# A change to a kernel

A Trainium2 kernel in raw Bass. Each change is traced through the code before it is run; then its result is given, and at the end why.

## The inputs

From the reference program:

~~~python
kernel_name = 'mk_decoder_postln_d1_seqx_r4_aee5e3'
~~~

The reference program's inputs, by name, type and shape:

~~~text
x: float32 [8, 256, 256]
ctx_1024: float32 [8, 256, 256]
L0_attn_A_log: float32 [256, 16]
L0_attn_W_B: float32 [16, 256]
L0_attn_W_C: float32 [256, 16]
L0_attn_D_skip: float32 [256]
L0_attn_log_dt: float32 [256]
L0_attn_W_in: float32 [512, 256]
L0_attn_b_in: float32 [512]
L0_attn_W_out: float32 [256, 256]
L0_attn_b_out: float32 [256]
L0_attn_ln_g: float32 [256]
L0_attn_ln_b: float32 [256]
L0_xattn_igate_w: float32 [8, 768]
L0_xattn_igate_b: float32 [8]
L0_xattn_fgate_w: float32 [8, 768]
L0_xattn_fgate_b: float32 [8]
L0_xattn_norm_w: float32 [256]
L0_ffn_gate_w: float32 [6, 256]
L0_ffn_gate_b: float32 [6]
L0_ffn_ew1: float32 [6, 256, 256]
L0_ffn_ew2: float32 [6, 256, 256]
L0_ffn_ew3: float32 [6, 256, 256]
L0_ffn_fc1: float32 [256, 256]
L0_ffn_fc2: float32 [256, 256]
L0_ffn_fc3: float32 [256, 256]
~~~

## The kernel

This version passes the check below. Parts that the changes do not touch are left out, as marked.

~~~python
import math
import concourse.bass as bass
from concourse import mybir
F32 = mybir.dt.float32
F32R = mybir.dt.float32r
BF16 = mybir.dt.bfloat16
I32 = mybir.dt.int32
ALU = mybir.AluOpType
ACT = mybir.ActivationFunctionType
X = mybir.AxisListType.X
P = 128
B, S, D = 8, 256, 256
T = B * S // P
KC = D // P
NG = 4
GT = T // NG
GN = GT * P
NS = 16
NH, DH = 8, 32
HG = P // DH
DV = DH + 1
NE = 6
EPS = 1e-5
LOG_FLOOR = -math.log(1e-8)
QK_SCALE = DH ** -0.5
MASKED = -1e30
C_LOGDT, C_DSKIP, C_BIN, C_LNG, C_LNB, C_ALOG, C_GB = 0, 2, 4, 8, 10, 12, 44
N_COLS = 46
def build(nc, x, ctx, ctx_t, cols, rows, win_t, wb_t, wc_t, wout_t, gates_t, moe_w, router_t, out):
    class Region:
        def __init__(self, start):
            self.at = start
        def __call__(self, name, shape, dt=F32):
            size = int(np_prod(shape[1:])) * (2 if dt == BF16 else 4)
            t = nc.alloc_sbuf_tensor_at(name, shape, dt, offset=self.at)
            self.at += (size + 31) // 32 * 32
            return t
    def np_prod(xs):
        n = 1
        for v in xs:
            n *= v
        return n
    keep = Region((nc.sbuf_base + 31) // 32 * 32)
    x_tm = keep("x_tm", [P, T, D])
    x1 = keep("x1", [P, T, D])
    xq_t = keep("xq_t", [P, KC, B * S])
    acc = keep("acc", [P, T, D])
# ... lines 48 to 51 left out
    ident = keep("ident", [P, P])
# ... lines 53 to 59 left out
    pow_e = keep("pow_e", [P, 16])
# ... lines 61 to 70 left out
    stats = keep("stats", [P, T, 6])
    mv = keep("mv", [P, T, 2])
    rstd = keep("rstd", [P, T])
# ... lines 74 to 142 left out
    fa = rr_("fa", [P, S])
# ... lines 144 to 149 left out
    mx = rr_("mx", [P, S])
    nmx = rr_("nmx", [P, S])
# ... lines 152 to 156 left out
    gm = rr_("gm", [P, 2, S], F32R)
# ... lines 158 to 187 left out
    ps = nc.alloc_psum_tensor("ps", [P, 8, 512], F32)
    apad = nc.dram_tensor("apad", [NS, 3 * P], F32).ap()
    gd = nc.dram_tensor("gd", [2, B, NH, S], F32).ap()
    md = nc.dram_tensor("md", [2, B, NH, NH, S], F32).ap()
    names = {}
    def sem(name):
        assert name not in names
        names[name] = nc.alloc_semaphore(name)
        return names[name]
    def wait(eng, s, n):
        if not isinstance(n, int) or n > 0:
            eng.wait_ge(s, n)
# ... lines 200 to 220 left out
    lns = [{k: sem(f"{k}_{i}") for k in ("stats", "aggr", "vareps", "rstd", "normed", "turned", "hi", "lo")}
           for i in range(2)]
# ... lines 223 to 229 left out
    s_gc, s_gs, s_gt, s_fa, s_fe, s_fl, s_em, s_e1, s_wx, s_gh, s_gl, s_tt, s_tok, s_gmd = (
        sem(n) for n in ("gates_copied", "gates_ordered", "gates_turned", "f_abs", "f_exp", "f_ln", "exp_neg_max",
                         "carry_weight", "key_weight", "gm_hi", "gm_lo", "rows_turned", "rows_copied", "gm_stored"))
    s_row_step = sem("row_step")
# ... lines 234 to 236 left out
     s_hw, s_r2) = (
# ... lines 238 to 250 left out
    U = 4 * (NE + 1)
    def tile_ps(bank, k):
        return ps[:, bank, k * P:(k + 1) * P]
    def gate_ps(t):
        return ps[:, 6, t * 2 * NH:(t + 1) * 2 * NH]
    block_cm = nc.Block()
    with block_cm as block:
        @block.sync
        def _(sp):
# ... lines 260 to 282 left out
            def load_k(i, b):
                for h in range(HG):
                    sp.dma_start(kbd[i][h * DH:(h + 1) * DH, :, h, :], cxv[:, :, h, bass.ds(b * S, S)])\
                        .then_inc(s_in[i], 16)
            def load_ctx_q(i, b):
                sp.dma_start(ctb[i][:], ctv[:, bass.ds(b * 2, 2), :]).then_inc(s_in[i], 16)
                sp.dma_start(qb[i][:], xq_t[:, :, bass.ds(b * S, S)]).then_inc(s_in[i], 16)
            def load_gates(i, b):
                sp.dma_start(decl[i][0:2 * NH, :].bitcast(F32),
                             bass.AP(gd.tensor, b * (NH * S), [[B * NH * S, 2], [S, NH], [1, S]])).then_inc(s_in[i], 16)
                sp.dma_start(decr[i][2 * NH:, :, :].rearrange("p h n -> p (h n)").bitcast(F32),
                             bass.AP(md.tensor, b * (NH * NH * S),
                                     [[B * NH * NH * S, 2], [NH * S, NH], [1, NH * S]])).then_inc(s_in[i], 16)
# ... lines 296 to 305 left out
                        .then_inc(s_oneh, 16)
            sp.wait_ge(s_yl, KC * NG)
            sp.wait_ge(s_o, 2 * NG)
            sp.wait_ge(s_q, KC * NG)
            for i in range(2):
                load_ctx_q(i, i)
            sp.wait_ge(s_gh, 2)
            sp.wait_ge(s_gl, 2)
            sp.dma_start(gd.rearrange("a b h n -> (a b h) n"), gm[:, 0, :].bitcast(F32)).then_inc(s_gmd, 16)
            sp.dma_start(bass.AP(md.tensor, 0, [[NH * NH * S, 2 * B], [NH * S + S, NH], [1, S]]),
                         gm[:, 1, :].bitcast(F32)).then_inc(s_gmd, 16)
            sp.wait_ge(s_gmd, 32)
            for i in range(2):
                load_gates(i, i)
            with sp.Fori(0, B // 2 - 1) as it:
                for i in range(2):
                    b = it * 2 + (i + 2)
                    sp.wait_ge(s_num, it * 8 + (i * 4 + 2))
                    load_k(i, b)
                    load_ctx_q(i, b)
# ... lines 326 to 330 left out
            for n in range(NG):
                sp.wait_ge(s_fout, GT * (n + 1))
                sp.dma_start(ov[:, n * GT:(n + 1) * GT, :], acc[:, n * GT:(n + 1) * GT, :]).then_inc(s_store, 16)
            sp.wait_ge(s_store, 16 * NG)
        @block.gpsimd
        def _(pool):
# ... lines 337 to 349 left out
            def rsqrt(eps_sem, n, lo, hi, src, done):
                pool.wait_ge(eps_sem, n)
                gp.tensor_tensor(src[:, lo:hi], src[:, lo:hi], pow_e[:, 0:hi - lo], ALU.pow).then_inc(done, 1)
# ... lines 353 to 392 left out
            def root_and_shift(n):
                rsqrt(s_ve1, n + 1, n * GT, (n + 1) * GT, rstd, s_rs1)
                pool.wait_ge(s_rs1, n + 1)
                gs = slice(n * GT, (n + 1) * GT)
                pool.wait_ge(s_neg, n + 1)
                gp.tensor_tensor(shift[:, gs], shift[:, gs], rstd[:, gs], ALU.mult).then_inc(s_shift, 1)
# ... lines 399 to 417 left out
            def values(b, i):
                pool.wait_ge(s_vm, b + 1)
                gp.tensor_tensor(vb[i][:, :, :, 0:DH],
                                 ctb[i][:, :, :].rearrange("p c (h d) -> p c h d", h=NH),
                                 vmean[:, :, :].unsqueeze(3).broadcast_to([P, 2, NH, DH]),
                                 ALU.subtract).then_inc(s_vb, 1)
                pool.wait_ge(s_vb, b + 1)
                wait(pool, s_st, b)
                gp.tensor_tensor(wv[:], vb[i][:, 0, :, :],
                                 tok[:, 3, bass.ds(b * NH, NH)].unsqueeze(2).broadcast_to([P, NH, DV]),
                                 ALU.mult).then_inc(s_wv, 1)
            def head_root(b):
                pool.wait_ge(s_var_step, b * 3 + 3)
                gp.tensor_tensor(rsd[:].rearrange("p a h -> p (a h)"), var[:].rearrange("p a h -> p (a h)"),
                                 pow_e[:, 0:2 * NH], ALU.pow).then_inc(s_rsd, 1)
            def residual(b):
                pool.wait_ge(s_hn, b + 1)
                hnv = hn[:].rearrange("p a h d -> p a (h d)")
                gp.tensor_tensor(hnv, hnv, norm_w_row.unsqueeze(1).broadcast_to([P, 2, D]), ALU.mult)\
                    .then_inc(s_hw, 1)
                pool.wait_ge(s_hw, b + 1)
                gp.tensor_tensor(x_tm[:, bass.ds(b * 2, 2), :], hnv, x1[:, bass.ds(b * 2, 2), :],
                                 ALU.add).then_inc(s_r2, 1)
            values(0, 0)
            values(1, 1)
            def pool_step(b, i, last=False):
                head_root(b - 1)
                if not last:
                    values(b + 1, 1 - i)
                residual(b - 1)
            with pool.Fori(0, B // 2 - 1) as it:
                pool_step(it * 2 + 1, 1)
                pool_step(it * 2 + 2, 0)
            pool_step(B - 1, 1, last=True)
            for n in range(2):
                rsqrt(lns[1]["vareps"], n + 1, n * GT, (n + 1) * GT, rstd, lns[1]["rstd"])
            head_root(B - 1)
            rsqrt(lns[1]["vareps"], 3, 2 * GT, 3 * GT, rstd, lns[1]["rstd"])
            residual(B - 1)
            rsqrt(lns[1]["vareps"], 4, 3 * GT, 4 * GT, rstd, lns[1]["rstd"])
            for u in range(U):
                e, n = divmod(u, 4)
                for f in range(KC):
                    pool.wait_ge(s_hh, KC * u + f + 1)
                    wait(pool, s_yr, 2 * (u - 1))
                    gp.tensor_tensor(hl[u % 2][:, f, :], hbuf[:, f, :], hh[u % 2][:, f, :].bitcast(F32),
                                     ALU.subtract).then_inc(s_hl, 1)
                if n == 1 and e < NE:
                    wait(pool, s_yr, 2 * 4 * e)
                    split_expert(pool, gp, nc, raw, wh, wl, s_raw, s_wh, s_wl, e + 1)
                if e == NE and n >= 1:
# ... lines 469 to 471 left out
        def _(act):
            sc = nc.scalar
            act.wait_ge(s_col, 16)
            sc.activation(dt[:], col[:, C_LOGDT:C_LOGDT + KC], ACT.Exp).then_inc(s_edt, 1)
            act.wait_ge(s_decay_step, 1)
            sc.activation(log_a[:], log_a[:], ACT.Exp).then_inc(s_ea, 1)
            act.wait_ge(s_decay_step, 4)
            sc.activation(half_pow[:, :, :, 1], log_a[:], ACT.Exp, scale=float(P)).then_inc(s_p128, 1)
            def powers(q):
                act.wait_ge(s_dmul, q + 1)
                v = decay_pow[:, 4 * q:4 * q + 4, :, :]
                sc.activation(v, v, ACT.Exp).then_inc(s_dexp, 1)
            def hi_parts(ln, n, first_bank, after=None):
                for c in range(KC):
                    act.wait_ge(ln["turned"], KC * n + c + 1)
                    sc.activation(xh[:, c, n * GN:(n + 1) * GN], ps[:, first_bank + c, :], ACT.Copy)\
                        .then_inc(ln["hi"], 1)
            def x_proj(n):
                for j in range(KC):
                    act.wait_ge(s_proj, KC * n + j + 1)
                    act.wait_ge(s_bin2, 1)
                    sc.activation(xq_t[:, j, n * GN:(n + 1) * GN], ps[:, 2 + j, :], ACT.Identity,
                                  bias=b_in2[:, j:j + 1]).then_inc(s_projc, 1)
            def gate_z(n, c):
                act.wait_ge(s_zp, KC * n + c + 1)
                sc.activation(z_t[:, c, n * GN:(n + 1) * GN], ps[:, 4 + c, :], ACT.Silu,
                              bias=b_in2[:, KC + c:KC + c + 1]).then_inc(s_zc, 1)
# ... lines 499 to 538 left out
            for n in range(NG + 2):
                if n < NG:
                    for c in range(KC):
                        act.wait_ge(s_y, KC * n + c + 1)
                        wait(act, s_o, 2 * (n - 1))
                        sc.activation(yh[n % 2][:, c, :], ybuf[n % 2][:, c, :], ACT.Copy).then_inc(s_yh, 1)
                if n >= 2:
                    act.wait_ge(s_shift, n - 1)
                    for t in range((n - 2) * GT, (n - 1) * GT):
                        sc.activation(x1[:, t, :], x_tm[:, t, :], ACT.Identity, bias=shift[:, t:t + 1],
                                      scale=rstd[:, t:t + 1]).then_inc(s_x1, 1)
                    for c in range(KC):
                        act.wait_ge(s_x1t, KC * (n - 2) + c + 1)
                        sc.activation(xq_t[:, c, (n - 2) * GN:(n - 1) * GN], ps[:, c, :], ACT.Copy).then_inc(s_q, 1)
            act.wait_ge(s_g, NG)
            sc.activation(small[:].rearrange("p t g -> p (t g)"), ps[:, 6, 0:T * 2 * NH], ACT.Copy)\
                .then_inc(s_gc, 1)
            act.wait_ge(s_gt, 1)
            sc.activation(fa[:], ps[:, 7, S:2 * S], ACT.Abs, bias=col[:, C_GB + 1:C_GB + 2]).then_inc(s_fa, 1)
            act.wait_ge(s_fa, 1)
            sc.activation(fe[:], fa[:], ACT.Exp, scale=-1.0).then_inc(s_fe, 1)
            act.wait_ge(s_fe, 1)
            sc.activation(fl[:], fe[:], ACT.Ln, bias=1.0).then_inc(s_fl, 1)
            act.wait_ge(s_row_step, 6)
            sc.activation(wx[:], g[:, 0:P], ACT.Exp, bias=nr127[:, 0:1]).then_inc(s_wx, 1)
            act.wait_ge(s_row_step, 5)
            sc.activation(e1[:], mx[:, P:S], ACT.Exp, scale=-1.0, bias=mx[:, P - 1:P]).then_inc(s_e1, 1)
            act.wait_ge(s_row_step, 8)
            sc.activation(em[:], mld[:], ACT.Exp, scale=-1.0).then_inc(s_em, 1)
            def act_step(b, i, first=False):
                def decay(gi):
                    g_ = b * 4 + gi
                    act.wait_ge(s_sc, g_ + 1)
                    wait(act, s_c, g_ - 1)
                    sc.activation(dec[:, gi % 2, :, :].rearrange("p h s -> p (h s)"), ps[:, gi % 2, :],
                                  ACT.Exp).then_inc(s_dec, 1)
                decay(0)
                decay(1)
                if not first:
                    square(b - 1, 1 - i)
                decay(2)
                decay(3)
                act.wait_ge(s_num, b * 4 + 2)
                sc.activation(nm[i][:, 0, :, :].rearrange("p h d -> p (h d)"), ps[:, 4, 0:NH * DV],
                              ACT.Copy).then_inc(s_n0, 1)
            def square(b, i):
                act.wait_ge(s_n0, b + 1)
                act.wait_ge(s_n1, b + 1)
                sc.activation(sq[:], nm[i][:, :, :, 0:DH], ACT.Square).then_inc(s_sq, 1)
            act_step(0, 0, first=True)
            with act.Fori(0, B // 2 - 1) as it:
                act_step(it * 2 + 1, 1)
                act_step(it * 2 + 2, 0)
            act_step(B - 1, 1)
            hi_parts(lns[1], 0, 6)
            square(B - 1, 1)
            def silu(u):
                for f in range(KC):
                    act.wait_ge(s_ab, KC * u + f + 1)
                    wait(act, s_h, KC * (u - 1) + f + 1)
                    sc.activation(sil[:, f, :], ps[:, 2 * f, :], ACT.Silu).then_inc(s_sil, 1)
                    act.wait_ge(s_h, KC * u + f + 1)
                    wait(act, s_yr, 2 * (u - 1))
                    sc.activation(hh[u % 2][:, f, :], hbuf[:, f, :], ACT.Copy).then_inc(s_hh, 1)
            hi_parts(lns[1], 1, 4)
            silu(0)
            hi_parts(lns[1], 2, 6)
            hi_parts(lns[1], 3, 6)
            for u in range(1, U):
                silu(u)
                if u == 3:
                    for n in range(NG):
                        act.wait_ge(s_lg, n + 1)
                        sc.activation(lgt[:, n * GN:(n + 1) * GN], ps[0:NE, 6 + n % 2, :], ACT.Copy)\
                            .then_inc(s_lgc, 1)
                elif u == 4:
                    act.wait_ge(s_gate, 1)
                    sc.activation(pe_[:], lg[:], ACT.Exp, scale=-1.0).then_inc(s_pexp, 1)
        @block.vector
        def _(dve):
            v = nc.vector
            def moments(n, src, sems, negate=False):
                st, ag, ve, rs_ = sems
                for t in range(n * GT, (n + 1) * GT):
                    v.bn_stats(stats[:, t, :], src[:, t, :]).then_inc(st, 1)
                for t in range(n * GT, (n + 1) * GT):
                    dve.wait_ge(st, t + 1)
                    v.bn_aggr(mv[:, t, :], stats[:, t, :]).then_inc(ag, 1)
                dve.wait_ge(ag, (n + 1) * GT)
                if negate:
                    v.tensor_scalar(shift[:, n * GT:(n + 1) * GT], mv[:, n * GT:(n + 1) * GT, 0], -1.0, None, ALU.mult)\
                        .then_inc(s_neg, 1)
                v.tensor_scalar(rstd[:, n * GT:(n + 1) * GT], mv[:, n * GT:(n + 1) * GT, 1], EPS, None,
                                ALU.add).then_inc(ve, 1)
            def normalise(n, src, sems, done_norm, dst):
                dve.wait_ge(sems[3], n + 1)
                for t in range(n * GT, (n + 1) * GT):
                    v.tensor_scalar(dst(t), src[:, t, :], mv[:, t, 0:1], rstd[:, t:t + 1],
                                    ALU.subtract, ALU.mult).then_inc(done_norm, 1)
            def stats_of(n, src, sems, done_norm, dst):
                moments(n, src, sems)
                normalise(n, src, sems, done_norm, dst)
# ... lines 641 to 656 left out
            def exponents(q):
                dims = [P, 4, KC, P]
                v.tensor_tensor(decay_pow[:, 4 * q:4 * q + 4, :, :],
                                tsteps[:].unsqueeze(1).unsqueeze(1).broadcast_to(dims),
                                log_a[:, :, 4 * q:4 * q + 4].rearrange("p c s -> p s c").unsqueeze(3)
                                .broadcast_to(dims), ALU.mult).then_inc(s_dmul, 1)
            def lo_parts(ln, n, first_bank):
                for c in range(KC):
                    dve.wait_ge(ln["hi"], KC * n + c + 1)
                    v.tensor_tensor(xl[:, c, n * GN:(n + 1) * GN], ps[:, first_bank + c, :],
                                    xh[:, c, n * GN:(n + 1) * GN].bitcast(F32), ALU.subtract)\
                        .then_inc(ln["lo"], 1)
            ln = lns[0]
            ln1_sems = (ln["stats"], ln["aggr"], ln["vareps"], ln["rstd"])
            def moments1(n):
                dve.wait_ge(s_x[n], 16)
                moments(n, x_tm, ln1_sems)
            def normalise1(n):
                normalise(n, x_tm, ln1_sems, ln["normed"], lambda t: x1[:, t, :])
# ... lines 676 to 720 left out
            for n in range(NG + 1):
# ... lines 722 to 733 left out
                if n >= 1:
                    m = n - 1
                    dve.wait_ge(s_x2b, m + 1)
                    for k in range(2):
                        dve.wait_ge(s_o, 2 * m + k + 1)
                        xt = x_tm[:, m * GT + 2 * k:m * GT + 2 * k + 2, :].rearrange("p t d -> p (t d)")
                        v.scalar_tensor_tensor(xt, xt, 2.0, ps[:, 2 + k, :], ALU.mult, ALU.add).then_inc(s_r, 1)
                    dve.wait_ge(s_r, 2 * n)
                    moments(m, x_tm, r1_sems, negate=True)
            dve.wait_ge(s_gc, 1)
            gv = small[:].rearrange("p (b c) (i h) -> p c i b h", c=2, i=2)
            for c in range(2):
                for dup in range(2):
                    v.tensor_copy(gsel[:, c, :, dup, :, :], gv[:, c, :, :, :]).then_inc(s_gs, 1)
            dve.wait_ge(s_gt, 1)
            dve.wait_ge(s_fa, 1)
            v.tensor_scalar(fm[:], ps[:, 7, S:2 * S], col[:, C_GB + 1:C_GB + 2], 0.0, ALU.add, ALU.min)\
                .then_inc(s_row_step, 1)
            dve.wait_ge(s_row_step, 1)
            dve.wait_ge(s_fl, 1)
            v.tensor_tensor(ls[:], fm[:], fl[:], ALU.subtract).then_inc(s_row_step, 1)
            dve.wait_ge(s_row_step, 2)
            v.tensor_tensor_scan(fcum[:], ones[:], ls[:], 0.0, ALU.mult, ALU.add).then_inc(s_row_step, 1)
            dve.wait_ge(s_row_step, 3)
            v.scalar_tensor_tensor(g[:], ps[:, 7, 0:S], col[:, C_GB:C_GB + 1], fcum[:], ALU.add, ALU.subtract)\
                .then_inc(s_row_step, 1)
            dve.wait_ge(s_row_step, 4)
            v.tensor_tensor_scan(mx[:], g[:], g[:], -3e38, ALU.max, ALU.max).then_inc(s_row_step, 1)
            dve.wait_ge(s_row_step, 5)
            v.tensor_scalar(nr127[:], mx[:, P - 1:P], -1.0, None, ALU.mult).then_inc(s_row_step, 1)
            v.tensor_scalar(nmx[:], mx[:], -1.0, None, ALU.mult).then_inc(s_row_step, 1)
            v.tensor_tensor(mld[:], fcum[:], mx[:], ALU.add).then_inc(s_row_step, 1)
            v.tensor_copy(gm[:, 0, :], g[:]).then_inc(s_gh, 1)
            dve.wait_ge(s_row_step, 7)
            v.tensor_copy(gm[:, 1, :], nmx[:]).then_inc(s_gh, 1)
            dve.wait_ge(s_gh, 2)
            H = B * NH
            v.tensor_tensor(gm[H:, 0, :], g[H:, :], gm[H:, 0, :].bitcast(F32), ALU.subtract).then_inc(s_gl, 1)
            v.tensor_tensor(gm[H:, 1, :], nmx[H:, :], gm[H:, 1, :].bitcast(F32), ALU.subtract).then_inc(s_gl, 1)
            dve.wait_ge(s_tt, 1)
            v.tensor_copy(tok[:, 0:3, :].rearrange("p k r -> p (k r)"), ps[:, 6, 0:3 * H]).then_inc(s_tok, 1)
            v.tensor_scalar(tok[:, 3, :], ps[:, 6, 3 * H:4 * H], QK_SCALE, None, ALU.mult).then_inc(s_tok, 1)
            def head_means(b, i):
                dve.wait_ge(s_in[i], (b + (2 - i)) * (B * 8) if not isinstance(b, int) else 128 * (b // 2 + 1))
                wait(dve, s_vm, b)
                v.tensor_reduce(vsum[:], ctb[i][:].rearrange("p c (h d) -> p c h d", h=NH), X, ALU.add)\
                    .then_inc(s_vs, 1)
                dve.wait_ge(s_vs, b + 1)
                wait(dve, s_vb, b)
                v.tensor_scalar(vmean[:], vsum[:], 1.0 / DH, None, ALU.mult).then_inc(s_vm, 1)
            def decayed(b, gi):
                g_ = b * 4 + gi
                dve.wait_ge(s_dec, g_ + 1)
                wait(dve, s_num, g_ - 3)
                v.scalar_tensor_tensor(cmat[:, gi, :, :].rearrange("p h s -> p (h s)"),
                                       ps[:, 2 + gi % 2, :], QK_SCALE,
                                       dec[:, gi % 2, :, :].rearrange("p h s -> p (h s)"),
                                       ALU.mult, ALU.mult).then_inc(s_c, 1)
            def mask_state(b):
                dve.wait_ge(s_st, b + 1)
                wait(dve, s_int, b)
                v.tensor_tensor(state[:].rearrange("p c h d -> p c (h d)"),
                                ps[:, 7, 0:2 * HG * DV].rearrange("p (c n) -> p c n", c=KC),
                                block_mask[:].rearrange("p h d -> p (h d)").unsqueeze(1)
                                .broadcast_to([P, KC, HG * DV]), ALU.mult).then_inc(s_sbd, 1)
            def carried(b):
                dve.wait_ge(s_int, b + 1)
                v.tensor_tensor(carry[:], ps[:, 6, 0:NH * DV].rearrange("p (h d) -> p h d", h=NH),
                                tok[:, 2, bass.ds(b * NH, NH)].unsqueeze(2).broadcast_to([P, NH, DV]),
                                ALU.mult).then_inc(s_car, 1)
            def normaliser(b, i):
                dve.wait_ge(s_car, b + 1)
                dve.wait_ge(s_num, b * 4 + 4)
                v.tensor_tensor(nm[i][:, 1, :, :].rearrange("p h d -> p (h d)"), ps[:, 5, 0:NH * DV],
                                carry[:].rearrange("p h d -> p (h d)"), ALU.add).then_inc(s_n1, 1)
                dve.wait_ge(s_n1, b + 1)
                dve.wait_ge(s_n0, b + 1)
                v.tensor_tensor(nrm[:], nm[i][:, :, :, DH], tok[:, 0:2, bass.ds(b * NH, NH)], ALU.max)\
                    .then_inc(s_norm_step, 1)
                dve.wait_ge(s_norm_step, b * 5 + 1)
                v.scalar_tensor_tensor(nrm[:], nm[i][:, :, :, DH], -1.0, nrm[:], ALU.mult, ALU.max)\
                    .then_inc(s_norm_step, 1)
                dve.wait_ge(s_norm_step, b * 5 + 2)
                v.tensor_scalar(nrm[:], nrm[:], 1e-6, None, ALU.add).then_inc(s_norm_step, 1)
                dve.wait_ge(s_norm_step, b * 5 + 3)
                v.reciprocal(rec[:], nrm[:]).then_inc(s_norm_step, 1)
                dve.wait_ge(s_norm_step, b * 5 + 4)
                v.tensor_tensor(rec2[:], rec[:], rec[:], ALU.mult).then_inc(s_norm_step, 1)
            def variance(b):
                dve.wait_ge(s_sq, b + 1)
                v.tensor_reduce(ssum[:], sq[:], X, ALU.add).then_inc(s_var_step, 1)
                dve.wait_ge(s_var_step, b * 3 + 1)
                dve.wait_ge(s_norm_step, b * 5 + 5)
                v.tensor_tensor(ssum[:], ssum[:], rec2[:], ALU.mult).then_inc(s_var_step, 1)
                dve.wait_ge(s_var_step, b * 3 + 2)
                v.tensor_scalar(var[:], ssum[:], 1.0 / DH, EPS, ALU.mult, ALU.add).then_inc(s_var_step, 1)
            def head_norm(b, i):
                dve.wait_ge(s_rsd, b + 1)
                v.tensor_tensor(rr[:], rsd[:], rec[:], ALU.mult).then_inc(s_rr, 1)
                dve.wait_ge(s_rr, b + 1)
                v.tensor_tensor(hn[:], nm[i][:, :, :, 0:DH], rr[:].unsqueeze(3).broadcast_to([P, 2, NH, DH]),
                                ALU.mult).then_inc(s_hn, 1)
            def dve_step(b, i, first=False, last=False):
                decayed(b, 0)
                decayed(b, 1)
                if not first:
                    normaliser(b - 1, 1 - i)
                mask_state(b)
                decayed(b, 2)
                if not first:
                    variance(b - 1)
                decayed(b, 3)
                carried(b)
                if not last and not first:
                    head_means(b + 1, 1 - i)
                if not first:
                    head_norm(b - 1, 1 - i)
            dve.wait_ge(s_tok, 2)
            head_means(0, 0)
            head_means(1, 1)
            dve_step(0, 0, first=True)
            with dve.Fori(0, B // 2 - 1) as it:
                dve_step(it * 2 + 1, 1)
                dve_step(it * 2 + 2, 0)
            dve_step(B - 1, 1, last=True)
            ln = lns[1]
            ln_sems = (ln["stats"], ln["aggr"], ln["vareps"], ln["rstd"])
            def moments2(n):
                dve.wait_ge(s_r2, 2 * (n + 1))
                moments(n, x_tm, ln_sems)
            def normalise2(n):
                normalise(n, x_tm, ln_sems, ln["normed"], lambda t: acc[:, t, :])
            def hidden(u):
                for f in range(KC):
                    dve.wait_ge(s_sil, KC * u + f + 1)
                    wait(dve, s_hl, KC * (u - 1) + f + 1)
                    v.tensor_tensor(hbuf[:, f, :], sil[:, f, :], ps[:, 2 * f + 1, :], ALU.mult).then_inc(s_h, 1)
            def accumulate(u):
                e, n = divmod(u, 4)
                for k in range(GT):
                    t = n * GT + k
                    dve.wait_ge(s_yr, 2 * u + k // 2 + 1)
                    y = ps[:, 4 + k // 2, (k % 2) * D:(k % 2 + 1) * D]
                    if e == 0:
                        v.tensor_tensor(acc[:, t, :], y, acc[:, t, :], ALU.add).then_inc(s_acc, 1)
                    else:
                        dve.wait_ge(s_acc, GT * (u - 4) + k + 1)
                        v.scalar_tensor_tensor(acc[:, t, :], y, ge[:, t, e - 1:e], acc[:, t, :],
                                               ALU.mult, ALU.add).then_inc(s_acc, 1)
                if e == NE:
                    dve.wait_ge(s_acc, GT * (u + 1))
                    stats_of(n, acc, (s_fst, s_fag, s_fve, s_frs), s_fout, lambda t: acc[:, t, :])
            bc = [P, T, NE]
            step = [0]
            def then(ins):
                step[0] += 1
                ins.then_inc(s_gate, 1)
                dve.wait_ge(s_gate, step[0])
            def add_gate_bias():
                dve.wait_ge(s_lg, NG + 1)
                then(v.tensor_tensor(lg[:], ps[:, 7, 0:T * NE].rearrange("p (t e) -> p t e", t=T),
                                     gate_b_row.unsqueeze(1).broadcast_to(bc), ALU.add))
# ... lines 896 to 899 left out
                def pick(p, m, onehot_out):
                    then(v.tensor_reduce(m[:], p[:], X, ALU.max))
                    then(v.tensor_tensor(eq[:], p[:], m[:].unsqueeze(2).broadcast_to(bc), ALU.is_equal))
                    then(v.tensor_tensor(kk[:], eq[:], prio[:].unsqueeze(1).broadcast_to(bc), ALU.mult))
                    then(v.tensor_reduce(km[:], kk[:], X, ALU.max))
                    then(v.tensor_tensor(onehot_out[:], kk[:], km[:].unsqueeze(2).broadcast_to(bc), ALU.is_equal))
# ... lines 906 to 908 left out
                then(v.tensor_tensor(oh1[:], oh1[:], oh2[:], ALU.add))
                then(v.tensor_tensor(oh1[:], oh1[:], pr[:], ALU.mult))
                then(v.tensor_tensor(m1[:], m1[:], m2[:], ALU.add))
                then(v.tensor_scalar(m1[:], m1[:], 1e-8, None, ALU.add))
                then(v.reciprocal(rw[:], m1[:]))
                then(v.tensor_tensor(ge[:], oh1[:], rw[:].unsqueeze(2).broadcast_to(bc), ALU.mult))
            moments2(0)
            moments2(1)
            normalise2(0)
            normalise2(1)
            lo_parts(ln, 0, 6)
            normaliser(B - 1, 1)
            lo_parts(ln, 1, 4)
            variance(B - 1)
            moments2(2)
            head_norm(B - 1, 1)
            normalise2(2)
            hidden(0)
            moments2(3)
            lo_parts(ln, 2, 6)
            normalise2(3)
            hidden(1)
            accumulate(0)
            lo_parts(ln, 3, 6)
            for u in range(2, U):
                hidden(u)
                if u == 4:
                    add_gate_bias()
                elif u == 5:
                    gating()
                accumulate(u - 1)
            accumulate(U - 1)
        @block.tensor
        def _(pe):
            te = nc.tensor
            def three(out_, wh_, wl_, rh_, rl_, first, last):
                te.matmul(out_, wh_, rh_, start=first, stop=False)
                te.matmul(out_, wl_, rh_, start=False, stop=False)
                return te.matmul(out_, wh_, rl_, start=False, stop=last)
# ... lines 948 to 958 left out
            def turn(lnx, n, src, first_bank, banks_read):
                pe.wait_ge(lnx["normed"], GT * (n + 1))
                wait(pe, lnx["lo"], banks_read)
                for c in range(KC):
                    for k in range(GT):
                        last_ = te.transpose(tile_ps(first_bank + c, k), src[:, n * GT + k, c * P:(c + 1) * P],
                                             ident[:])
                    last_.then_inc(lnx["turned"], 1)
            def project(n, j, c):
                sl = slice(n * GN, (n + 1) * GN)
                return three(ps[:, 2 + j, :], wih[:, c, j * P:(j + 1) * P], wil[:, c, j * P:(j + 1) * P],
                             xh[:, c, sl], xl[:, c, sl], c == 0, c == KC - 1)
            def project_x(n, j):
                pe.wait_ge(lns[0]["lo"], KC * (n + 1))
                pe.wait_ge(s_wil, 1)
                wait(pe, s_projc, KC * (n - 1) + j + 1)
                for c in range(KC):
                    last_ = project(n, j, c)
                last_.then_inc(s_proj, 1)
            def project_z(n, j, c):
                pe.wait_ge(lns[0]["lo"], KC * NG)
                wait(pe, s_zc, KC * (n - 1) + j + 1)
                last_ = project(n, KC + j, c)
                if c == KC - 1:
                    last_.then_inc(s_zp, 1)
# ... lines 984 to 993 left out
            def decay_sums(first, last):
                for s in range(first, last):
                    pe.wait_ge(s_dexp, s // 4 + 1)
                    for c in range(KC):
                        last_ = te.matmul(ps[:, 7, s:s + 2 * NS:NS], decay_pow[:, s, c, :], half_pow[:, c, s, :],
                                          start=c == 0, stop=c == KC - 1)
                return last_
            def context_gates(t):
                pe.wait_ge(s_gwc, 1)
                pe.wait_ge(s_cxt, 16)
                for c in range(KC):
                    te.matmul(gate_ps(t), cx_t[:, c, t * P:(t + 1) * P], gw_ctx[:, c, :],
                              start=t == 0 and c == 0, stop=False)
# ... lines 1007 to 1066 left out
            def mix(n):
                pe.wait_ge(s_xmtc, n + 1)
                pe.wait_ge(s_wc3, 2)
                pe.wait_ge(s_zc, KC * NG)
                for c in range(KC):
                    wait(pe, s_u, KC * (n - 1) + c + 1)
                    te.matmul(ps[:, 4 + c, :], wc3[:, c * P:(c + 1) * P], xm_t[:, n * GN:(n + 1) * GN],
                              start=True, stop=True).then_inc(s_wcd, 1)
# ... lines 1075 to 1085 left out
            def turn_x1(n):
                pe.wait_ge(s_x1, GT * (n + 1))
                wait(pe, s_q, KC * n)
                for c in range(KC):
                    for k in range(GT):
                        last_ = te.transpose(tile_ps(c, k), x1[:, n * GT + k, c * P:(c + 1) * P], ident[:])
                    last_.then_inc(s_x1t, 1)
            def gates(n):
                pe.wait_ge(s_q, KC * (n + 1))
                for t in range(n * GT, (n + 1) * GT):
                    for c in range(KC):
                        last_ = te.matmul(gate_ps(t), xq_t[:, c, t * P:(t + 1) * P], gw[:, c, :],
                                          start=False, stop=t == T - 1 and c == KC - 1)
                last_.then_inc(s_g, 1)
# ... lines 1100 to 1117 left out
            H = B * NH
# ... lines 1119 to 1141 left out
            def numerator(b, i, gi):
                c, hg = divmod(gi, 2)
                pe.wait_ge(s_c, b * 4 + (gi + 1))
                pe.wait_ge(s_vb, b + 1)
                wait(pe, s_n1 if c else s_n0, b)
                for h in range(HG):
                    hd = hg * HG + h
                    last_ = te.matmul(ps[:, 4 + c, hd * DV:(hd + 1) * DV], cmat[:, gi, h, :],
                                      vb[i][:, c, hd, :], start=True, stop=True)
                last_.then_inc(s_num, 1)
            def state_sum(b, i):
                pe.wait_ge(s_wv, b + 1)
                wait(pe, s_sbd, b)
                for hg in range(2):
                    last_ = te.matmul(ps[:, 7, hg * HG * DV:(hg + 1) * HG * DV], ctb[i][:, 0, hg * P:(hg + 1) * P],
                                      wv[:, hg * HG:(hg + 1) * HG, :].rearrange("p h d -> p (h d)"),
                                      start=True, stop=True)
                last_.then_inc(s_st, 1)
            def carry_sum(b, i):
                pe.wait_ge(s_sbd, b + 1)
                wait(pe, s_car, b)
                for hg in range(2):
                    last_ = te.matmul(ps[:, 6, hg * HG * DV:(hg + 1) * HG * DV], qb[i][:, hg, P:S],
                                      state[:, hg, :, :].rearrange("p h d -> p (h d)"), start=True, stop=True)
                last_.then_inc(s_int, 1)
            def pe_step(b, i, first=False):
                pe.wait_ge(s_in[i], (b + (2 - i)) * (B * 8) if not isinstance(b, int) else 128 * (b // 2 + 1))
                scores(b, i, 0)
                if not first:
                    numerator(b - 1, 1 - i, 2)
                scores(b, i, 1)
                if not first:
                    numerator(b - 1, 1 - i, 3)
                state_sum(b, i)
                scores(b, i, 2)
                numerator(b, i, 0)
                scores(b, i, 3)
                carry_sum(b, i)
                numerator(b, i, 1)
            pe_step(0, 0, first=True)
            with pe.Fori(0, B // 2 - 1) as it:
                pe_step(it * 2 + 1, 1)
                pe_step(it * 2 + 2, 0)
            pe_step(B - 1, 1)
            numerator(B - 1, 1, 2)
            numerator(B - 1, 1, 3)
            pe.wait_ge(s_car, B)
            pe.wait_ge(s_sbd, B)
            def up(u):
                e, n = divmod(u, 4)
                pe.wait_ge(s_wl, 3 * (e + 1))
                sl = slice(n * GN, (n + 1) * GN)
                for f in range(KC):
                    wait(pe, s_h, KC * (u - 1) + f + 1)
                    for m in range(2):
                        for c in range(KC):
                            fs = slice(f * P, (f + 1) * P)
                            last_ = three(ps[:, 2 * f + m, :], wh[e % 2][:, m, c, fs], wl[e % 2][:, m, c, fs],
                                          xh[:, c, sl], xl[:, c, sl], c == 0, c == KC - 1)
                    last_.then_inc(s_ab, 1)
            def down(u):
                e, n = divmod(u, 4)
                pe.wait_ge(s_hl, KC * (u + 1))
                for k in range(GT):
                    wait(pe, s_acc, GT * (u - 1) + 2 * (k // 2) + 2)
                    for f in range(KC):
                        last_ = three(ps[:, 4 + k // 2, (k % 2) * D:(k % 2 + 1) * D],
                                      hh[u % 2][:, f, k * P:(k + 1) * P], hl[u % 2][:, f, k * P:(k + 1) * P],
                                      wh[e % 2][:, 2, f, :], wl[e % 2][:, 2, f, :], f == 0, f == KC - 1)
                    if k % 2:
                        last_.then_inc(s_yr, 1)
            def logits(n):
                pe.wait_ge(s_wr2, 2)
                wait(pe, s_lgc, n - 1)
                for c in range(KC):
                    sl = slice(n * GN, (n + 1) * GN)
                    last_ = three(ps[0:NE, 6 + n % 2, :], wrh[:, c, :], wrl[:, c, :], xh[:, c, sl], xl[:, c, sl],
                                  c == 0, c == KC - 1)
                last_.then_inc(s_lg, 1)
            turn(lns[1], 0, acc, 6, 0)
            pe.wait_ge(s_n0, B)
            pe.wait_ge(s_n1, B)
            turn(lns[1], 1, acc, 4, 0)
            pe.wait_ge(lns[1]["lo"], KC)
            up(0)
            turn(lns[1], 2, acc, 6, KC)
            pe.wait_ge(lns[1]["lo"], KC * 2)
            up(1)
            down(0)
            turn(lns[1], 3, acc, 6, KC * 3)
            for u in range(2, U):
                if u <= 3:
                    pe.wait_ge(lns[1]["lo"], KC * (u + 1))
                up(u)
                if u == 3:
                    logits(0)
                    logits(1)
                elif u == 4:
                    pe.wait_ge(s_lgc, NG)
                    for t in range(T):
                        last = te.transpose(ps[:, 7, t * NE:(t + 1) * NE], lgt[:, t * P:(t + 1) * P],
                                            ident[0:NE, 0:NE])
                    last.then_inc(s_lg, 1)
                down(u - 1)
                if u == 3:
# ... lines 1247 to 1249 left out
def split_expert(pool, gp, nc, raw, wh, wl, s_raw, s_wh, s_wl, e):
    pool.wait_ge(s_raw, 16 * (e + 1))
    for m in range(3):
        gp.tensor_copy(wh[e % 2][:, m], raw[:, m]).then_inc(s_wh, 1)
        pool.wait_ge(s_wh, 3 * e + m + 1)
        gp.tensor_tensor(wl[e % 2][:, m], raw[:, m], wh[e % 2][:, m].bitcast(F32), ALU.subtract).then_inc(s_wl, 1)
def kernel(**inputs):
# ... lines 1257 to 1261 left out
    def by_part(v):
        return v.reshape(-1, P).T
    def per_row(v):
        return np.tile(v, 2 * B).reshape(P, 1)
# ... lines 1266 to 1286 left out
    args = [nc.dram_tensor(k, v.shape, mb.dt.from_np(v.dtype), kind="ExternalInput").ap() for k, v in arrays.items()]
    o = nc.dram_tensor("out_x", (B * S, D), mb.dt.float32, kind="ExternalOutput").ap()
# ... lines 1289 to 1292 left out
~~~

## The check

Each version is built for the chip and then run in the instruction-level simulator with its race detector on. The run must end, and the outputs must be finite and agree with the reference within bounds. A version can fail by a data race, a semaphore race, a deadlock, NaN or inf, wrong values, a read of memory that it has not written, or a refusal by the build. The simulator fills memory that was never written with NaN and refuses most reads of bytes that still belong to an earlier tile. The race detector takes semaphore waits and drains, with what follows from them, as order. Queue order serves between TensorE's matmuls and transposes, except in the row-tile case below; on another engine it does not order a compute instruction's write after an earlier compute instruction's read, whatever the distance. It also counts as data races, when nothing orders them, two engines on one PSUM bank and 32-partition quadrant, reads included; two matmuls from different row tiles of one tiling mode into one bank and quadrant; and two Pool instructions in which different Q7 cores both read or both write the same 16 partitions, the cores being counted from each operand's start partition. A wait on an engine's compute instruction covers its earlier compute instructions. Most reads of SBUF or PSUM bytes last written under another tensor's name are refused, padding included.

## Change 1, to the kernel above

~~~diff
--- before.py
+++ after.py
@@ -309,9 +309,9 @@
             sp.wait_ge(s_q, KC * NG)
             for i in range(2):
                 load_ctx_q(i, i)
-            sp.wait_ge(s_gh, 2)
+            sp.wait_ge(s_gl, 1)
+            sp.dma_start(gd.rearrange("a b h n -> (a b h) n"), gm[:, 0, :].bitcast(F32)).then_inc(s_gmd, 16)
             sp.wait_ge(s_gl, 2)
-            sp.dma_start(gd.rearrange("a b h n -> (a b h) n"), gm[:, 0, :].bitcast(F32)).then_inc(s_gmd, 16)
             sp.dma_start(bass.AP(md.tensor, 0, [[NH * NH * S, 2 * B], [NH * S + S, NH], [1, S]]),
                          gm[:, 1, :].bitcast(F32)).then_inc(s_gmd, 16)
             sp.wait_ge(s_gmd, 32)
@@ -438,23 +438,29 @@
                 pool.wait_ge(s_hw, b + 1)
                 gp.tensor_tensor(x_tm[:, bass.ds(b * 2, 2), :], hnv, x1[:, bass.ds(b * 2, 2), :],
                                  ALU.add).then_inc(s_r2, 1)
+            def norm2_root(b, i):
+                pool.wait_ge(lns[1]["vareps"], b + 1)
+                gp.tensor_tensor(rstd[:, 2 * i:2 * i + 2], rstd[:, 2 * i:2 * i + 2], pow_e[:, 0:2], ALU.pow)\
+                    .then_inc(lns[1]["rstd"], 1)
             values(0, 0)
             values(1, 1)
-            def pool_step(b, i, last=False):
+            def pool_step(b, i, norm2=True, last=False):
+                if norm2:
+                    norm2_root(b - 2, i)
                 head_root(b - 1)
                 if not last:
                     values(b + 1, 1 - i)
                 residual(b - 1)
-            with pool.Fori(0, B // 2 - 1) as it:
-                pool_step(it * 2 + 1, 1)
+            pool_step(1, 1, norm2=False)
+            with pool.Fori(0, B // 2 - 2) as it:
                 pool_step(it * 2 + 2, 0)
+                pool_step(it * 2 + 3, 1)
+            pool_step(B - 2, 0)
             pool_step(B - 1, 1, last=True)
-            for n in range(2):
-                rsqrt(lns[1]["vareps"], n + 1, n * GT, (n + 1) * GT, rstd, lns[1]["rstd"])
             head_root(B - 1)
-            rsqrt(lns[1]["vareps"], 3, 2 * GT, 3 * GT, rstd, lns[1]["rstd"])
+            norm2_root(B - 2, 0)
             residual(B - 1)
-            rsqrt(lns[1]["vareps"], 4, 3 * GT, 4 * GT, rstd, lns[1]["rstd"])
+            norm2_root(B - 1, 1)
             for u in range(U):
                 e, n = divmod(u, 4)
                 for f in range(KC):
@@ -550,16 +556,17 @@
                     for c in range(KC):
                         act.wait_ge(s_x1t, KC * (n - 2) + c + 1)
                         sc.activation(xq_t[:, c, (n - 2) * GN:(n - 1) * GN], ps[:, c, :], ACT.Copy).then_inc(s_q, 1)
+            sc.activation(fa[0:1, 0:1], ident[0:1, 0:1], ACT.Exp).then_inc(s_fa, 1)
             act.wait_ge(s_g, NG)
             sc.activation(small[:].rearrange("p t g -> p (t g)"), ps[:, 6, 0:T * 2 * NH], ACT.Copy)\
                 .then_inc(s_gc, 1)
             act.wait_ge(s_gt, 1)
             sc.activation(fa[:], ps[:, 7, S:2 * S], ACT.Abs, bias=col[:, C_GB + 1:C_GB + 2]).then_inc(s_fa, 1)
-            act.wait_ge(s_fa, 1)
+            act.wait_ge(s_fa, 2)
             sc.activation(fe[:], fa[:], ACT.Exp, scale=-1.0).then_inc(s_fe, 1)
             act.wait_ge(s_fe, 1)
             sc.activation(fl[:], fe[:], ACT.Ln, bias=1.0).then_inc(s_fl, 1)
-            act.wait_ge(s_row_step, 6)
+            act.wait_ge(s_row_step, 7)
             sc.activation(wx[:], g[:, 0:P], ACT.Exp, bias=nr127[:, 0:1]).then_inc(s_wx, 1)
             act.wait_ge(s_row_step, 5)
             sc.activation(e1[:], mx[:, P:S], ACT.Exp, scale=-1.0, bias=mx[:, P - 1:P]).then_inc(s_e1, 1)
@@ -586,11 +593,12 @@
                 act.wait_ge(s_n1, b + 1)
                 sc.activation(sq[:], nm[i][:, :, :, 0:DH], ACT.Square).then_inc(s_sq, 1)
             act_step(0, 0, first=True)
+            act_step(1, 1)
             with act.Fori(0, B // 2 - 1) as it:
-                act_step(it * 2 + 1, 1)
                 act_step(it * 2 + 2, 0)
-            act_step(B - 1, 1)
+                act_step(it * 2 + 3, 1)
             hi_parts(lns[1], 0, 6)
+            hi_parts(lns[1], 1, 2)
             square(B - 1, 1)
             def silu(u):
                 for f in range(KC):
@@ -600,12 +608,12 @@
                     act.wait_ge(s_h, KC * u + f + 1)
                     wait(act, s_yr, 2 * (u - 1))
                     sc.activation(hh[u % 2][:, f, :], hbuf[:, f, :], ACT.Copy).then_inc(s_hh, 1)
-            hi_parts(lns[1], 1, 4)
             silu(0)
             hi_parts(lns[1], 2, 6)
-            hi_parts(lns[1], 3, 6)
             for u in range(1, U):
                 silu(u)
+                if u == 2:
+                    hi_parts(lns[1], 3, 6)
                 if u == 3:
                     for n in range(NG):
                         act.wait_ge(s_lg, n + 1)
@@ -746,7 +754,7 @@
                 for dup in range(2):
                     v.tensor_copy(gsel[:, c, :, dup, :, :], gv[:, c, :, :, :]).then_inc(s_gs, 1)
             dve.wait_ge(s_gt, 1)
-            dve.wait_ge(s_fa, 1)
+            dve.wait_ge(s_fa, 2)
             v.tensor_scalar(fm[:], ps[:, 7, S:2 * S], col[:, C_GB + 1:C_GB + 2], 0.0, ALU.add, ALU.min)\
                 .then_inc(s_row_step, 1)
             dve.wait_ge(s_row_step, 1)
@@ -759,17 +767,18 @@
                 .then_inc(s_row_step, 1)
             dve.wait_ge(s_row_step, 4)
             v.tensor_tensor_scan(mx[:], g[:], g[:], -3e38, ALU.max, ALU.max).then_inc(s_row_step, 1)
+            H = B * NH
+            v.tensor_copy(gm[:, 0, :], g[:]).then_inc(s_gh, 1)
             dve.wait_ge(s_row_step, 5)
+            v.tensor_scalar(nmx[:], mx[:], -1.0, None, ALU.mult).then_inc(s_row_step, 1)
+            dve.wait_ge(s_gh, 1)
+            v.tensor_tensor(gm[H:, 0, :], g[H:, :], gm[H:, 0, :].bitcast(F32), ALU.subtract).then_inc(s_gl, 1)
+            dve.wait_ge(s_row_step, 6)
+            v.tensor_copy(gm[:, 1, :], nmx[:]).then_inc(s_gh, 1)
             v.tensor_scalar(nr127[:], mx[:, P - 1:P], -1.0, None, ALU.mult).then_inc(s_row_step, 1)
-            v.tensor_scalar(nmx[:], mx[:], -1.0, None, ALU.mult).then_inc(s_row_step, 1)
+            dve.wait_ge(s_gh, 2)
+            v.tensor_tensor(gm[H:, 1, :], nmx[H:, :], gm[H:, 1, :].bitcast(F32), ALU.subtract).then_inc(s_gl, 1)
             v.tensor_tensor(mld[:], fcum[:], mx[:], ALU.add).then_inc(s_row_step, 1)
-            v.tensor_copy(gm[:, 0, :], g[:]).then_inc(s_gh, 1)
-            dve.wait_ge(s_row_step, 7)
-            v.tensor_copy(gm[:, 1, :], nmx[:]).then_inc(s_gh, 1)
-            dve.wait_ge(s_gh, 2)
-            H = B * NH
-            v.tensor_tensor(gm[H:, 0, :], g[H:, :], gm[H:, 0, :].bitcast(F32), ALU.subtract).then_inc(s_gl, 1)
-            v.tensor_tensor(gm[H:, 1, :], nmx[H:, :], gm[H:, 1, :].bitcast(F32), ALU.subtract).then_inc(s_gl, 1)
             dve.wait_ge(s_tt, 1)
             v.tensor_copy(tok[:, 0:3, :].rearrange("p k r -> p (k r)"), ps[:, 6, 0:3 * H]).then_inc(s_tok, 1)
             v.tensor_scalar(tok[:, 3, :], ps[:, 6, 3 * H:4 * H], QK_SCALE, None, ALU.mult).then_inc(s_tok, 1)
@@ -833,15 +842,42 @@
                 dve.wait_ge(s_rr, b + 1)
                 v.tensor_tensor(hn[:], nm[i][:, :, :, 0:DH], rr[:].unsqueeze(3).broadcast_to([P, 2, NH, DH]),
                                 ALU.mult).then_inc(s_hn, 1)
-            def dve_step(b, i, first=False, last=False):
+            ln = lns[1]
+            def stats2(b, i):
+                for k in range(2):
+                    v.bn_stats(stats[:, 2 * i + k, :], x_tm[:, bass.ds(b * 2 + k, 1), :]
+                               .rearrange("p t d -> p (t d)")).then_inc(ln["stats"], 1)
+            def moments2(b, i):
+                for k in range(2):
+                    v.bn_aggr(mv[:, 2 * i + k, :], stats[:, 2 * i + k, :]).then_inc(ln["aggr"], 1)
+                dve.wait_ge(ln["aggr"], b * 2 + 2)
+                v.tensor_scalar(rstd[:, 2 * i:2 * i + 2], mv[:, 2 * i:2 * i + 2, 1], EPS, None, ALU.add)\
+                    .then_inc(ln["vareps"], 1)
+            def normalise2(b, i):
+                dve.wait_ge(ln["rstd"], b + 1)
+                for k in range(2):
+                    v.tensor_scalar(acc[:, bass.ds(b * 2 + k, 1), :].rearrange("p t d -> p (t d)"),
+                                    x_tm[:, bass.ds(b * 2 + k, 1), :].rearrange("p t d -> p (t d)"),
+                                    mv[:, 2 * i + k, 0:1], rstd[:, 2 * i + k:2 * i + k + 1],
+                                    ALU.subtract, ALU.mult).then_inc(ln["normed"], 1)
+            def dve_step(b, i, first=False, norm2=True, last=False):
                 decayed(b, 0)
                 decayed(b, 1)
                 if not first:
                     normaliser(b - 1, 1 - i)
+                if norm2:
+                    dve.wait_ge(s_r2, b - 1)
                 mask_state(b)
+                if norm2:
+                    stats2(b - 2, i)
+                    dve.wait_ge(ln["stats"], b * 2 - 2)
                 decayed(b, 2)
+                if norm2:
+                    moments2(b - 2, i)
                 if not first:
                     variance(b - 1)
+                if norm2:
+                    normalise2(b - 2, i)
                 decayed(b, 3)
                 carried(b)
                 if not last and not first:
@@ -851,18 +887,13 @@
             dve.wait_ge(s_tok, 2)
             head_means(0, 0)
             head_means(1, 1)
-            dve_step(0, 0, first=True)
-            with dve.Fori(0, B // 2 - 1) as it:
-                dve_step(it * 2 + 1, 1)
+            dve_step(0, 0, first=True, norm2=False)
+            dve_step(1, 1, norm2=False)
+            with dve.Fori(0, B // 2 - 2) as it:
                 dve_step(it * 2 + 2, 0)
+                dve_step(it * 2 + 3, 1)
+            dve_step(B - 2, 0)
             dve_step(B - 1, 1, last=True)
-            ln = lns[1]
-            ln_sems = (ln["stats"], ln["aggr"], ln["vareps"], ln["rstd"])
-            def moments2(n):
-                dve.wait_ge(s_r2, 2 * (n + 1))
-                moments(n, x_tm, ln_sems)
-            def normalise2(n):
-                normalise(n, x_tm, ln_sems, ln["normed"], lambda t: acc[:, t, :])
             def hidden(u):
                 for f in range(KC):
                     dve.wait_ge(s_sil, KC * u + f + 1)
@@ -912,25 +943,29 @@
                 then(v.tensor_scalar(m1[:], m1[:], 1e-8, None, ALU.add))
                 then(v.reciprocal(rw[:], m1[:]))
                 then(v.tensor_tensor(ge[:], oh1[:], rw[:].unsqueeze(2).broadcast_to(bc), ALU.mult))
-            moments2(0)
-            moments2(1)
-            normalise2(0)
-            normalise2(1)
             lo_parts(ln, 0, 6)
+            lo_parts(ln, 1, 2)
             normaliser(B - 1, 1)
-            lo_parts(ln, 1, 4)
             variance(B - 1)
-            moments2(2)
+            dve.wait_ge(s_r2, B - 1)
+            stats2(B - 2, 0)
+            dve.wait_ge(ln["stats"], T - 2)
+            moments2(B - 2, 0)
             head_norm(B - 1, 1)
-            normalise2(2)
+            normalise2(B - 2, 0)
             hidden(0)
-            moments2(3)
+            dve.wait_ge(s_r2, B)
+            stats2(B - 1, 1)
+            dve.wait_ge(ln["stats"], T)
+            moments2(B - 1, 1)
             lo_parts(ln, 2, 6)
-            normalise2(3)
             hidden(1)
+            normalise2(B - 1, 1)
             accumulate(0)
+            hidden(2)
             lo_parts(ln, 3, 6)
-            for u in range(2, U):
+            accumulate(1)
+            for u in range(3, U):
                 hidden(u)
                 if u == 4:
                     add_gate_bias()
@@ -1179,19 +1214,17 @@
                 carry_sum(b, i)
                 numerator(b, i, 1)
             pe_step(0, 0, first=True)
+            pe_step(1, 1)
             with pe.Fori(0, B // 2 - 1) as it:
-                pe_step(it * 2 + 1, 1)
                 pe_step(it * 2 + 2, 0)
-            pe_step(B - 1, 1)
-            numerator(B - 1, 1, 2)
-            numerator(B - 1, 1, 3)
-            pe.wait_ge(s_car, B)
-            pe.wait_ge(s_sbd, B)
-            def up(u):
+                pe_step(it * 2 + 3, 1)
+            def up(u, second_banks_read=0):
                 e, n = divmod(u, 4)
                 pe.wait_ge(s_wl, 3 * (e + 1))
                 sl = slice(n * GN, (n + 1) * GN)
                 for f in range(KC):
+                    if f == 1:
+                        wait(pe, lns[1]["lo"], second_banks_read)
                     wait(pe, s_h, KC * (u - 1) + f + 1)
                     for m in range(2):
                         for c in range(KC):
@@ -1218,21 +1251,27 @@
                     last_ = three(ps[0:NE, 6 + n % 2, :], wrh[:, c, :], wrl[:, c, :], xh[:, c, sl], xl[:, c, sl],
                                   c == 0, c == KC - 1)
                 last_.then_inc(s_lg, 1)
+            numerator(B - 1, 1, 2)
+            pe.wait_ge(s_car, B)
+            pe.wait_ge(s_sbd, B)
             turn(lns[1], 0, acc, 6, 0)
+            numerator(B - 1, 1, 3)
+            pe.wait_ge(s_c, 4 * B)
+            turn(lns[1], 1, acc, 2, 0)
+            pe.wait_ge(s_dec, 4 * B)
+            pe.wait_ge(lns[1]["lo"], KC)
+            up(0, KC * 2)
+            turn(lns[1], 2, acc, 6, KC)
+            up(1)
             pe.wait_ge(s_n0, B)
             pe.wait_ge(s_n1, B)
-            turn(lns[1], 1, acc, 4, 0)
-            pe.wait_ge(lns[1]["lo"], KC)
-            up(0)
-            turn(lns[1], 2, acc, 6, KC)
-            pe.wait_ge(lns[1]["lo"], KC * 2)
-            up(1)
             down(0)
-            turn(lns[1], 3, acc, 6, KC * 3)
             for u in range(2, U):
                 if u <= 3:
                     pe.wait_ge(lns[1]["lo"], KC * (u + 1))
                 up(u)
+                if u == 2:
+                    turn(lns[1], 3, acc, 6, KC * 3)
                 if u == 3:
                     logits(0)
                     logits(1)
~~~

### Trace

1. The diff, hunk by hunk.
 - SP: the `gd` store of `gm[:, 0, :]` waits `s_gl >= 1`, the `md` store `s_gl >= 2`; the `s_gh` wait goes.
 - Pool: `norm2_root(b, i)` on `rstd[:, 2i:2i+2]`, per batch, loop re-cut to B//2-2 trips.
 - ACT: a dummy Exp into `fa[0:1, 0:1]` increments `s_fa`; thresholds go to 2; `wx` waits `s_row_step >= 7`; loop re-cut; `hi_parts(…, 1, 2)` uses banks 2, 3; `hi_parts(3)` moves after `silu(2)`.
 - DVE: gate rows reordered; LN2 done per batch in `stats2`, `moments2`, `normalise2`; tail reordered.
 - PE: loop re-cut; tail turns use banks 2, 3 for n=1; `numerator` 2 and 3 interleaved; waits moved.

2. Gate rows. `s_row_step` order: fm 1, ls 2, fcum 3, g 4, mx 5, nmx 6, nr127 7, mld 8. `gm[:,0]` copy reads g after the `>= 4` wait. nmx reads mx after 5. The first subtract waits `s_gh >= 1`. The copy of nmx waits 6. The second subtract waits `s_gh >= 2`. mld reads mx and fcum, covered. ACT `wx` needs nr127: 7 is now nr127. `em` waits 8, `e1` waits 5. All are DVE increments in engine order, so each value has one meaning.

3. SP stores. Does `s_gl >= 1` cover `gm[:,0,:]` on all 128 partitions? Rows 0..63 come from the copy, earlier on DVE, and a wait on an instruction covers its earlier ones. Rows 64.. come from the subtract itself. The `md` store at `s_gl >= 2` is the same for row 1. PE transposing g-like rows (left out) waits on its own thresholds; lines 1119 to 1141 are left out, and may wait on `s_row_step`. If a transpose of nmx, mld and wx/e1/em waited on `s_row_step` 7 for nmx, nmx is now 6, so 7 still covers it; 8 covers all.

4. `fa` dummy. It reads `ident[0:1,0:1]`; the loader of ident is not printed, but ACT has waited on `s_x1t`, raised by transposes that read ident, so ident is written and ordered. The write of `fa[0:1,0:1]` precedes the Abs write of `fa` on ACT: write after write on one engine. Is it ordered? Between them ACT waits `s_g`, then `s_gt >= 1`. `s_gt` is raised by PE after gsel copies, which wait `s_gc`, which the ACT copy to `small` raises after the dummy. A wait on that ACT instruction covers the earlier dummy, so the order closes by a round trip. `s_fa` is 1 from the dummy, 2 from Abs; both users wait 2. Could another user of `s_fa` sit in left-out lines? The waits printed are the natural ones. `fa` lies in region `rr_`, possibly sharing bytes with earlier tensors such as weights or y buffers. The dummy now writes before `s_g` and `s_gt`, earlier than any gate-row write. What ACT has observed: `s_x1t` for n=3, meaning PE finished `turn_x1(3)`, after `out_project` and x1; `s_shift` 4, so DVE's `moments(3)` is complete. Aliased buffers used by SSM work (PE, DVE, Pool before) are consumed by then. An unprinted layout, partly left out; nothing printed shows a late reader other than gates matmuls reading `xq_t` and `gw`, and the load of other buffers.

5. Pool trips. `pool_step(1)` without norm2; loop B//2-2 = 2 trips: b=2,3,4,5; then 6, 7. `norm2_root(b-2)`: b=2 gives 0 with i=0, waits vareps 1. b=7 gives 5, slot 1. Then 6 slot 0, 7 slot 1. Total rstd increments 8. Slot parity agrees with DVE.
 Pool's op reads and writes `rstd` [P,2] with `pow_e[:,0:2]`, legal SBUF operands. Pool order between successive norm2 uses different slots or goes through DVE.

6. Deadlock check, middle trip b=2. DVE `dve_step(2,0)`: decayed 0, 1; normaliser(1); wait `s_r2 >= 1`; mask; stats2(0); decayed 2; moments2(0) raises vareps 1; variance(1); normalise2(0) waits rstd 1. Pool at step 2 does norm2_root(0) first, then head_root(1) needing `s_var_step` 6 from variance(1). Pool reaches step 2 after residual(0), which needs `s_hn` 1 from head_norm(0) at the end of DVE step 1. Pool's values(2) in step 1 needs `s_vm` 3 from head_means(2) in dve_step(1), before head_norm(0), and `wait(s_st, 2)`, from PE state_sum(1), done. PE state_sum(2) waits wv 3, given. `s_r2 >= 1` is from residual(0), after values(2). No cycle. head_norm(1) then waits rsd 2: Pool has rooted after norm2. Closed.

7. Slot reuse. stats2(2) writes stats slot 0 after bn_aggr(0), which DVE waited for via aggr 2. bn_aggr(2) writes mv slot 0, read by normalise2(0), a DVE read followed by a DVE write, on which queue order does not serve. Ordering: between them DVE waits `s_r2 >= 3`, from Pool residual(2), which waits `s_hn` 3 by head_norm(2) in dve_step(3), after normalise2(0) in step 2. That covers. rstd slot likewise. For b=6 in the tail: stats2(6,0) waits `s_r2` 7, from residual(6), after head_norm(6) in step 7, past normalise2(4) in step 6. b=7: `s_r2` 8 needs head_norm(7), before normalise2(6), and slot 1's normalise2(5) is in step 7, earlier. Good. stats RAW: waits stats `b*2-2` in step b: at b=2, 2; T-2=14; T=16. Aggr `b*2+2`: 2 to 16. Initial use: LN1 stats, moments(m) r1 reads of mv, rstd and the ACT x1 reads of rstd all precede the gates, which need x1, q and g. Closed.

8. `x_tm` and `acc`. stats2(b) reads x_tm after `s_r2 >= b+1`. normalise2 writes acc tiles; earlier readers of acc are unprinted, but the base also overwrites acc only later, at tail; now from step 2. acc's role before is unknown (SSM buffers aliasing acc may exist), though those end before gates. PE turn reads acc after `normed >= 4(n+1)`: 2 tiles per batch, so batches 0,1 make n=0. Good.

9. ACT loop: step 0, 1, then it=0..2: 2..7. PE the same. The dynamic expression `(b + (2 - i)) * 64`: b=2,i=0: 256; static b=1: 128; b=3,i=1: 256, matching. SP still waits `s_num` `it*8+(i*4+2)` unchanged. DVE head_means(b+1, 1-i) at static b=1 uses 2 with static formula 128*(2)=256, right for slot 0. In the static step b=6: head_means(7,1): 128*4=512; right. Does its order keep `s_in` distinct? Same counts.

10. PE tail. numerator(7,2) writes bank 5. turn(0) into banks 6, 7 after `s_car` 8 and `s_sbd` 8. numerator(7,3) next. turn(1) into banks 2, 3 after `s_c >= 32`: all decayed reads of banks 2, 3 complete. up(0) f=0 writes banks 0, 1 after `s_dec` 32 and waits lo 2; f=1 writes banks 2, 3 after lo 4, when lo_parts(1) has read them. ACT hi_parts(1) reads are before lo. turn(2) waits lo 2. turn(3) waits lo 6, after up(2). down(0) writes banks 4, 5 after `s_n0`, `s_n1` 8. Logits banks 6, 7 at u=3: up(3) waits lo 8. Good. up(1) needs xh, xl for n=1: lo 4, waited in up(0). up(2) waits lo 6.

11. Tail cycles. DVE: lo(0), lo(1), normaliser(7), variance(7), stats2(6), moments2(6), head_norm(7), normalise2(6), hidden(0), stats2(7), moments2(7), lo(2), hidden(1), normalise2(7), accumulate(0), hidden(2), lo(3). normalise2(6) waits rstd 7: Pool does head_root(7), norm2_root(6), residual(7). variance(7) precedes. lo(2) waits hi(2): ACT after silu(0), needs turn(2), which needs normed 12? turn n=2 wants `GT*3 = 12` tiles = batches 4, 5, finished by step 7. Good. hi ACT order: hi 0, hi 1, square(7), silu(0). square needs `s_n1` 8 from normaliser, after lo(1), which needs hi(1). Fine. hidden(0) waits sil; ACT silu(0) waits ab(0), PE up(0), needing lo 4. Fine. hh(0) before hi(2): silu(0) waits `s_h` after hidden(0). hidden(1): silu(1) waits ab from up(1), after turn(2). `s_hl` waits: Pool reaches u=0 after norm2_root(7), which needs moments2(7), ahead of hidden(1). norm2_root(7) is before hidden(1)'s `s_hl` 1; good. accumulate(0): down(0) needs hl 2, fine. up(2) needs lo 6. hidden(2) waits sil(2) from up(2); silu(2) waits `s_yr` 2, from down(0), before up(2). hi(3) needs turn(3) after up(2), normed 16, given by normalise2(7). down(1) follows turn(3): waits acc of accumulate(0). lo(3), then accumulate(1). up(3) waits lo 8, h(2). Fine. silu(2) then hi(3) then silu(3). The loop then runs accumulate(u-1) from u=3. No cycle.

12. LN2 acc for n=0: accumulate(0) writes acc tiles 0..3, read by turn(0), complete long before. Forecast: the riskiest new access is the reuse of slots mv/rstd, closed by `dve.wait_ge(s_r2, b - 1)`; the early `fa` write rests partly on unprinted layout. A pass is likeliest.

Verdict before the run: it passes the check (chance of passing: 77 in 100).

### Result

The version passed the check.

## Why change 1 passed

A near version deadlocked:

~~~text
DeadlockException: Deadlock detected!
simulate(): machine quiescent with 50 timeline(s) still parked — deadlock:
  core 0 I-1149: parked on SemWait { wait: SyncWait { sync_type: semaphore, id: 162, ant_name: Some("turned_1"), wait_mode: sem_ge_imm, wait_value: Some(7), wait_reg: None }, receive_overhead_ns: 8 }
  core 0 I-2310: parked on SemWait { wait: SyncWait { sync_type: semaphore, id: 237, ant_name: Some("silu_done"), wait_mode: sem_ge_imm, wait_value: Some(3), wait_reg: None }, receive_overhead_ns: 11 }
[cut]
~~~

From that version to this one:

~~~diff
--- before.py
+++ after.py
@@ -611,7 +611,8 @@
             silu(0)
             hi_parts(lns[1], 2, 6)
-            hi_parts(lns[1], 3, 6)
             for u in range(1, U):
                 silu(u)
+                if u == 2:
+                    hi_parts(lns[1], 3, 6)
                 if u == 3:
                     for n in range(NG):
~~~

The riskiest place is the tail, where the fourth turn now sits behind `up(2)` on TensorE: `if u == 2: turn(lns[1], 3, acc, 6, KC * 3)`. ScalarE's `hi_parts(lns[1], 3, 6)` first waits `turned` for KC*3+1 = 7, which only that turn raises. `up(2)` at f=0 waits `s_h` 3, raised by `hidden(1)`, which waits `s_sil` 3, raised by `silu(1)`. `hidden(1)` also stands ahead of `normalise2(B - 1, 1)`, whose increments bring `normed` to the 16 that the turn waits for.

So `hi_parts(3)` must come after `silu(1)` on ScalarE. In this version it follows `silu(2)`, reached through `if u == 2:`, and the chain runs out: `silu(2)` needs `up(2)` and `hidden(2)`, neither of which needs the fourth turn.

The near version kept `hi_parts(3)` straight after `hi_parts(2)`, ahead of `silu(1)`. Its message fits: I-1149 parked on `turned_1` >= 7 is that `hi_parts`, and I-2310 parked on `silu_done` >= 3 is `hidden(1)`; that these two are those lines follows from the values. In the earlier kernel `hi_parts(3)` was also ahead of `silu(1)`, but there `turn(3)` preceded `up(2)` and `normalise2(3)` preceded `hidden(1)`. The rule, that each engine's in-order stream blocks at an unmet wait, comes from the code and the message.

On a chip. No chip run of this version is shown, and a pass in the simulator leaves that open.

The trace in hindsight. The forecast was right. Step 11 decided it: it places hi(3) behind silu(2), turn(3) behind up(2), and `normed` 16 behind hidden(1), and finds the chain ends. The last step nonetheless named the `mv` and `rstd` slot reuse as the riskiest access, whereas the near version's run shows the order of hi(3) to be a place that does break. Steps 3, 4 and 8 rested partly on left-out lines: who waits on `s_row_step` among the transposes, where `s_gt` is raised and what shares bytes with `fa`, and the earlier use of `acc`. The pass settles those for the simulator's check only.

To carry over. When a producer such as a transpose is moved behind later work on one engine, check that its consumer's wait on another engine also moves behind whatever that later work needs from the consumer's engine, here `silu(1)`.
